# A change to a kernel

A Trainium2 kernel in raw Bass. Each change is traced through the code before it is run; then its result is given, and at the end why.

## The inputs

From the reference program:

~~~python
kernel_name = 'mk_flamingo_gated_d1_seqx_r8_214b67'
~~~

The reference program's inputs, by name, type and shape:

~~~text
x: float32 [32, 64, 256]
ctx_2048: float32 [32, 64, 256]
g_xattn: float32 [1]
g_ffn: float32 [1]
L0_xattn_Wq: float32 [512, 64]
L0_xattn_Wkv: float32 [1024, 64]
L0_xattn_Wout: float32 [64, 512]
L0_xattn_bout: float32 [64]
L0_ffn_gate_w: float32 [8, 256]
L0_ffn_w1: float32 [8, 128, 256]
L0_ffn_w2: float32 [8, 256, 128]
L0_ffn_w3: float32 [8, 128, 256]
L0_ffn_ws1: float32 [128, 256]
L0_ffn_ws2: float32 [256, 128]
L0_ffn_ws3: float32 [128, 256]
~~~

## The kernel

This version passes the check below. Parts that the changes do not touch are left out, as marked.

~~~python
from contextlib import ExitStack
import numpy as np
import concourse.bass as bass
from concourse import mybir
F32 = mybir.dt.float32
F32R = mybir.dt.float32r
ALU = mybir.AluOpType
ACT = mybir.ActivationFunctionType
AX = mybir.AxisListType
P = 128
B, C, N = 32, 64, 256
HEADS, DH = 8, 64
E_ROUTED, INTER = 8, 128
EXPERTS = E_ROUTED + 1
D = N
PAIRS = B // 2
JB = N // P
DB = D // P
EPS = 1e-5
CHUNK = 512
TILES = CHUNK // P
CHUNKS = B * C // CHUNK
W_COLS = EXPERTS * (2 * DB * INTER + D)
W_STEP = W_COLS // B
RING = ["G0", "G1", "U0", "G2", "G3", "S0", "S1", "S2", "S3", "U1", "S4", "S5", "S6", "S7"]
RN = len(RING)
K_ID, K_HEAD, K_PAIR, K_FOLD, K_DEN, K_RANK = 0, 128, 136, 648, 712, 776
K_COLS = 784
def constants():
    k = np.zeros((P, K_COLS), np.float32)
    k[:, K_ID:K_ID + P] = np.eye(P)
    for h in range(HEADS):
        k[C + h, K_HEAD + h] = 1
        row = 32 * (h % 4) + h // 4
        at = K_PAIR + P * (h // 2) + C * (h % 2)
        k[row, at:at + C] = 1
    k[:, K_FOLD:K_FOLD + C] = np.vstack([np.eye(C), np.eye(C)])
    k[:, K_DEN:K_DEN + 32] = 1
    k[:, K_DEN + 1] = 0
    k[:, K_DEN + 32 + 1] = 1
    k[:, K_RANK:K_RANK + E_ROUTED] = E_ROUTED - np.arange(E_ROUTED)
    return k
def need(eng, sem, value):
    if not isinstance(value, int) or value > 0:
        eng.wait_ge(sem, value)
def build(nc, x, ctx_in, g_xattn, g_ffn, wq, wk, wv, woT, bout, gateT, w_all, consts, out):
    with ExitStack() as stack:
        def sb(name, shape, dt=F32):
            return stack.enter_context(nc.sbuf_tensor(name, shape, dt))
        def bank(name):
            return stack.enter_context(nc.psum_tensor(name, [P, 512], F32))
        def sem(name):
            return stack.enter_context(nc.semaphore(name))
        kst = sb("kst", [P, K_COLS])
        ident_r = sb("ident_r", [P, P], F32R)
        pair_r = sb("pair_r", [P, HEADS // 2, P], F32R)
        mhl = sb("mhl", [P, HEADS, P], F32R)
        nhl = sb("nhl", [P, HEADS, C], F32R)
        gates = sb("gates", [P, 2])
        tg = sb("tg", [P, 2])
# ... lines 61 to 70 left out
        x1 = sb("x1", [P, PAIRS, D])
# ... lines 72 to 82 left out
        def attn_sb(name, shape, dt=F32):
            return attention.enter_context(nc.sbuf_tensor(name, shape, dt))
# ... lines 85 to 99 left out
        ex = [attn_sb(f"ex{h}", [P, JB, N]) for h in range(HEADS)]
        wq2, wk2, wv2 = (ex[h].rearrange("p b (k c) -> p (b k) c", c=2 * C).rearrange("p k (r c) -> p k r c", r=2) for h in range(3))
        wo = ex[3][:, 0, :].rearrange("p (k c) -> p k c", c=C)
        os_ = [attn_sb(f"os{q}", [P, HEADS // 2, N]) for q in range(2)]
        rz = attn_sb("rz", [P, N])
        rzh = attn_sb("rzh", [P, N], F32R)
        rzl = attn_sb("rzl", [P, N], F32R)
        acc = attn_sb("acc", [P, N])
        xr = attn_sb("xr", [P, N])
        ps = [bank("ps0"), bank("ps1")]
        pt = [bank("pt0"), bank("pt1")]
        po = [bank("po0"), bank("po1")]
        pz, pm = bank("pz"), bank("pm")
        setup_in = sem("setup_in")
        small_in = sem("small_in")
        w_in = [sem(f"w_in{q}") for q in range(2)]
        consts_done = sem("consts_done")
# ... lines 117 to 141 left out
        mt_done = sem("mt_done")
        st_done = sem("st_done")
        exp_done = sem("exp_done")
        av_done = sem("av_done")
        z_done = sem("z_done")
        os_done = sem("os_done")
        recip_done = sem("recip_done")
        rzh_done = sem("rzh_done")
        rzl_done = sem("rzl_done")
        rb_done = sem("rb_done")
        mul_done = sem("mul_done")
        add_done = sem("add_done")
        sum_done = sem("sum_done")
        y_done = sem("y_done")
        xr_done = sem("xr_done")
        res_done = sem("res_done")
        bnt_done = sem("bnt_done")
# ... lines 159 to 167 left out
        lg_done = sem("lg_done")
# ... lines 169 to 182 left out
        def body_loop(eng, step, finish):
            step(0, 0)
            step(0, 1)
            with eng.Fori(1, PAIRS - 1) as it:
                step(it, 0)
                step(it, 1)
            step(PAIRS - 1, 0)
            step(PAIRS - 1, 1)
            finish()
        def known(v, limit):
            return not isinstance(v, int) or v < limit
        block = attention.enter_context(nc.Block())
        @block.sync
        def _(sp):
            def load(b, q, b_after):
                need(sp, xn_done, b_after)
                for r in (0, C):
                    sp.dma_start(raw_x[q][r:r + C, :], x[bass.ds(b, 1), :, :].rearrange("o c n -> (o c) n")).then_inc(x_in[q], 16)
                need(sp, cl_done, b_after)
                for r in (0, C):
                    sp.dma_start(raw_c[q][r:r + C, :], ctx_in[bass.ds(b, 1), :, :].rearrange("o c n -> (o c) n")).then_inc(c_in[q], 16)
            for t, w in ((wq2, wq), (wk2, wk), (wv2, wv)):
                for r in range(2):
                    sp.dma_start(t[:, :, r, :], w.rearrange("(k p) c -> p k c", p=P)).then_inc(setup_in, 16)
            sp.dma_start(wo[:, :, :], woT.rearrange("(k p) c -> p k c", p=P)).then_inc(setup_in, 16)
            sp.dma_start(kst[:, :], consts).then_inc(setup_in, 16)
            load(0, 0, 0)
            load(1, 1, 0)
            for t, g in enumerate((g_xattn, g_ffn)):
                sp.dma_start(gates[:, t:t + 1], g.rearrange("(a o) -> a o", a=1).broadcast_to([P, 1])).then_inc(small_in, 16)
            for r in (0, C):
                sp.dma_start(bo[r:r + C, :], bout.rearrange("(c o) -> c o", o=1)).then_inc(small_in, 16)
            sp.dma_start(gate_t[:, :, :], gateT.rearrange("(k p) e -> p k e", p=P)).then_inc(small_in, 16)
            def step(it, p):
                s = 2 * it + p
                need(sp, wl_done, s - 1)
                sp.dma_start(w_raw[p][:, :], w_all[:, bass.ds(s * W_STEP, W_STEP)]).then_inc(w_in[p], 16)
                if known(s + 2, B):
                    load(s + 2, p, s + 1)
                if p == 0:
                    need(sp, res_done, 2 * it)
                    sp.dma_start(xr[:, :], x[bass.ds(2 * it, 2), :, :].rearrange("b c n -> (b c) n")).then_inc(xr_in, 16)
            body_loop(sp, step, lambda: None)
        @block.tensor
        def _(pe):
            pe.wait_ge(setup_in, 16 * 8)
            for h in range(HEADS):
                r, k = DH * (h % 2), h // 2
                pe.matmul(ps[h % 2][:, P * k:P * k + P], wk2[r:r + DH, k, :, :].rearrange("d r c -> d (r c)"),
                          wq2[r:r + DH, k, :, :].rearrange("d r c -> d (r c)"), start=True, stop=True)
            for h in range(HEADS):
                r, k = DH * (h % 2), h // 2
                mm = pe.matmul(pt[h % 2][:, C * k:C * k + C], wv2[r:r + DH, k, :, :].rearrange("d r c -> d (r c)"),
                               wo[r:r + DH, k, :], start=True, stop=True)
            mm.then_inc(mprod_done, 1)
            pe.wait_ge(mhl_done, 4)
            pe.wait_ge(consts_done, 3)
# ... lines 240 to 268 left out
            def max_rows(b, free_sem, free_at):
                need(pe, max_done, 8 * b + 8)
                need(pe, free_sem, free_at)
                for ib in range(JB):
                    mm = pe.matmul(pm[:, P * ib:P * ib + P], nmax[:, ib, :], ident_r[:, :], start=True, stop=True)
                mm.then_inc(mt_filled, 1)
            def scores(s, p, h):
                if h == 0:
                    need(pe, xl_done, s + 1)
                    need(pe, mt_done, s + 1)
                    need(pe, gs_done, 4 * s + 4)
                need(pe, exp_done, 8 * s + h - 1)
                for jb in range(JB):
                    js = slice(P * jb, P * jb + P)
                    pe.matmul(pt[h % 2][:, N * jb:N * jb + N], ghl[p][:, h, js], xh[p][:, :], start=True, stop=False)
                    mm = pe.matmul(pt[h % 2][:, N * jb:N * jb + N], ghs[p][:, h, js], xlm[p][:, :], start=False, stop=True)
                mm.then_inc(st_done, 1)
            def weighted(s, p, k):
                need(pe, exp_done, 8 * s + 2 * k + 2)
                need(pe, u_done, 2 * s + 2)
                need(pe, os_done, 4 * s + k - 1)
                for jb in range(JB):
                    for r in range(2):
                        h = 2 * k + r
                        mm = pe.matmul(po[k % 2][C * r:C * r + C, 0:N], u[p][:, jb, h, :], ex[h][:, jb, :],
                                       start=(jb == 0), stop=(jb == JB - 1))
                mm.then_inc(av_done, 1)
            def denominators(s, k):
                if k == 0:
                    need(pe, recip_done, s)
                for jb in range(JB):
                    for t in range(4):
                        mm = pe.matmul(pz[32 * t:32 * t + 32, 0:N], kst[:, K_DEN + 32 * k:K_DEN + 32 * k + 32],
                                       ex[4 * k + t][:, jb, :], start=(k == 0 and jb == 0), stop=(k == 1 and jb == JB - 1))
                mm.then_inc(z_done, 1)
            def spread(f, k):
                if k == 0:
                    need(pe, rzl_done, f + 1)
                    need(pe, mt_done, f + 2 if known(f + 1, B) else B)
                else:
                    need(pe, mul_done, 2 * f + 1)
                for r in range(2):
                    o = pm[:, N * r:N * r + N]
                    pe.matmul(o, pair_r[:, 2 * k + r, :], rzh[:, :], start=True, stop=False)
                    mm = pe.matmul(o, pair_r[:, 2 * k + r, :], rzl[:, :], start=False, stop=True)
                mm.then_inc(rb_done, 1)
            def fold(f, fp):
                need(pe, sum_done, f + 1)
                need(pe, mul_done, 2 * f + 2)
                pe.matmul(pm[C * fp:C * fp + C, 0:N], kst[:, K_FOLD:K_FOLD + C], acc[:, :], start=True, stop=True).then_inc(y_done, 1)
            def turn(pair, f):
                need(pe, xn2_done, pair + 1)
                need(pe, res_done, f + 1)
                for db in range(DB):
                    mm = pe.transpose(pm[:, P * db:P * db + P], xn2[:, P * db:P * db + P], kst[:, K_ID:K_ID + P])
                mm.then_inc(tr_done, 1)
            def route(pair):
                need(pe, xt_done, pair + 1)
                for db in range(DB):
                    mm = pe.matmul(pm[:, 0:E_ROUTED], xt[:, db, :], gate_t[:, db, :], start=(db == 0), stop=(db == DB - 1))
                mm.then_inc(lg_filled, 1)
            for use in RING:
                ring(use, 0, 0)
            max_rows(0, mhl_done, 0)
            def step(it, p):
# ... lines 334 to 338 left out
                def r(*uses):
                    if nxt:
                        for use in uses:
                            ring(use, n, q)
                scores(s, p, 0)
                r("G0")
                scores(s, p, 1)
                r("G1", "U0")
                scores(s, p, 2)
                r("G2")
                if fin:
                    spread(f, 0)
                scores(s, p, 3)
                r("G3")
                weighted(s, p, 0)
                if fin:
                    spread(f, 1)
                r("S0")
                scores(s, p, 4)
                r("S1")
                scores(s, p, 5)
                r("S2")
                weighted(s, p, 1)
                denominators(s, 0)
                r("S3", "U1")
                scores(s, p, 6)
                if fin:
                    fold(f, q)
                r("S4")
                scores(s, p, 7)
                r("S5")
                if tok:
                    turn(it - 1, f)
                weighted(s, p, 2)
                r("S6", "S7")
                if tok:
                    route(it - 1)
                weighted(s, p, 3)
                if nxt:
                    if tok:
                        max_rows(n, lg_done, it)
                    else:
                        max_rows(n, res_done, s)
                denominators(s, 1)
            def finish():
                spread(B - 1, 0)
                spread(B - 1, 1)
                fold(B - 1, 1)
                turn(PAIRS - 1, B - 1)
                route(PAIRS - 1)
            body_loop(pe, step, finish)
        @block.scalar
        def _(act):
            act.wait_ge(mprod_done, 1)
            for r in range(2):
                act.activation(mhl[:, r:HEADS:2, :], ps[r][:, :].rearrange("p (k c) -> p k c", c=P), ACT.Copy).then_inc(mhi_done, 1)
            for r in range(2):
                act.activation(nhl[:, r:HEADS:2, :], pt[r][:, 0:4 * C].rearrange("p (k c) -> p k c", c=C), ACT.Copy).then_inc(mhi_done, 1)
            act.wait_ge(small_in, 16 * 5)
            act.activation(tg[:, :], gates[:, :], ACT.Tanh).then_inc(tanh_done, 1)
            def g_high(b, q, i):
                need(act, ring_filled, RN * b + RING.index(f"G{i}") + 1)
                src = ps[RING.index(f"G{i}") % 2]
                act.activation(ghl[q][:, 2 * i:2 * i + 2, :].rearrange("p h j -> p (h j)"), src[:, :], ACT.Copy).then_inc(gh_done, 1)
                act.activation(ghs[q][0:C, 2 * i:2 * i + 2, :].rearrange("p h j -> p (h j)"), src[0:C, :], ACT.Copy).then_inc(gs_done, 1)
            def u_out(b, q, i):
                need(act, ring_filled, RN * b + RING.index(f"U{i}") + 1)
                act.activation(u[q][:, i, :, :].rearrange("p h c -> p (h c)"), ps[RING.index(f"U{i}") % 2][:, :], ACT.Copy).then_inc(u_done, 1)
            def expo(s, h):
                need(act, st_done, 8 * s + h + 1)
                need(act, z_done, 2 * s - 1 + h // 4)
                act.activation(ex[h][:, :, :].rearrange("p b i -> p (b i)"), pt[h % 2][:, :], ACT.Exp).then_inc(exp_done, 1)
            def sums_out(s, p, k):
                need(act, av_done, 4 * s + k + 1)
                if k == 0:
                    need(act, sum_done, s - 1)
                act.activation(os_[p][:, k, :], po[k % 2][:, 0:N], ACT.Copy).then_inc(os_done, 1)
            def rz_high(f):
                need(act, recip_done, f + 1)
                need(act, rb_done, 2 * f)
                act.activation(rzh[:, :], rz[:, :], ACT.Copy).then_inc(rzh_done, 1)
            def turned(pair):
                need(act, tr_done, pair + 1)
                need(act, lg_filled, pair)
                need(act, xtl_done, pair)
                act.activation(xt[:, :, :].rearrange("p b t -> p (b t)"), pm[:, 0:D], ACT.Copy).then_inc(xt_done, 1)
                need(act, xt_done, pair + 1)
                act.activation(xth[:, :, bass.ds(P * pair, P)], xt[:, :, :], ACT.Copy).then_inc(xth_done, 1)
            for i, use in enumerate(RING):
                if use[0] == "G":
# ... lines 429 to 431 left out
            def step(it, p):
                s, q = 2 * it + p, 1 - p
                n, f = s + 1, s - 1
                nxt = known(n, B)
                fin = not isinstance(s, int) or s > 0
                tok = p == 1 and (not isinstance(it, int) or it > 0)
                expo(s, 0)
                if nxt:
                    g_high(n, q, 0)
                expo(s, 1)
                if nxt:
                    g_high(n, q, 1)
                if fin:
                    rz_high(f)
                if nxt:
                    u_out(n, q, 0)
                expo(s, 2)
                if nxt:
                    g_high(n, q, 2)
                expo(s, 3)
                if nxt:
                    g_high(n, q, 3)
                sums_out(s, p, 0)
                expo(s, 4)
                expo(s, 5)
                sums_out(s, p, 1)
                if nxt:
                    u_out(n, q, 1)
                expo(s, 6)
                expo(s, 7)
                if tok:
                    turned(it - 1)
                sums_out(s, p, 2)
                sums_out(s, p, 3)
            def finish():
                rz_high(B - 1)
                turned(PAIRS - 1)
            body_loop(act, step, finish)
        @block.vector
        def _(dve):
            dve.memset(nmax[:, :, :].bitcast(F32), 0.0).then_inc(zero_done, 1)
            for q in range(2):
                dve.memset(xlm[q][C:P, :].bitcast(F32), 0.0).then_inc(zero_done, 1)
            dve.wait_ge(setup_in, 16 * 8)
            dve.tensor_scalar(ident_r[:, :], kst[:, K_ID:K_ID + P], 1.0, None, ALU.mult).then_inc(consts_done, 1)
            dve.tensor_scalar(pair_r[:, :, :].rearrange("p k m -> p (k m)"), kst[:, K_PAIR:K_PAIR + 4 * P], 1.0, None, ALU.mult).then_inc(consts_done, 1)
            def stats(b, q, i):
                need(dve, x_in[q], 32 * i)
                dve.bn_stats(bn6[q][:, :], raw_x[q][:, :]).then_inc(bn_done, 1)
            def aggregate(b, q):
                dve.bn_aggr(mv[q][:, :], bn6[q][:, :]).then_inc(stats_done, 1)
            def norm(b, q):
                need(dve, rstd_done, b + 1)
                need(dve, st_done, 8 * (b - 1))
                dve.tensor_scalar(xh[q][:, :], raw_x[q][:, :], mv[q][:, 0:1], rstd[q][:, 0:1], ALU.subtract, ALU.mult).then_inc(xh_done, 1)
                need(dve, xl_done, b)
                dve.tensor_scalar(xn[:, :], raw_x[q][0:C, :], mv[q][0:C, 0:1], rstd[q][0:C, 0:1], ALU.subtract, ALU.mult).then_inc(xn_done, 1)
# ... lines 489 to 504 left out
            def g_low(b, q, i):
                need(dve, gh_done, 4 * b + i + 1)
                lo = ghl[q][C:P, 2 * i:2 * i + 2, :].rearrange("p h j -> p (h j)")
                dve.tensor_tensor(lo, ps[RING.index(f"G{i}") % 2][C:P, :], lo.bitcast(F32), ALU.subtract).then_inc(gl_done, 1)
            def maxima(b, h):
                k = RING.index(f"S{h}")
                need(dve, ring_filled, RN * b + k + 1)
                dve.tensor_reduce(nmax[:, :, C + h], ps[k % 2][:, :].rearrange("p (b j) -> p b j", j=N), AX.X, ALU.max, negate=True).then_inc(max_done, 1)
            def max_in(b, q):
                need(dve, mt_filled, b + 1)
                dve.tensor_copy(xlm[q][C:C + HEADS, :], pm[C:C + HEADS, 0:N]).then_inc(mt_done, 1)
            def recip(f):
                need(dve, z_done, 2 * f + 2)
                need(dve, rzl_done, f)
                dve.reciprocal(rz[:, :], pz[:, 0:N]).then_inc(recip_done, 1)
            def divide(f, fp, k):
                need(dve, rb_done, 2 * f + k + 1)
                need(dve, os_done, 4 * f + 2 * k + 2)
                o = os_[fp][:, 2 * k:2 * k + 2, :].rearrange("p k i -> p (k i)")
                dve.tensor_tensor(o, o, pm[:, :], ALU.mult).then_inc(mul_done, 1)
            def residual(f, fp, pair):
                need(dve, y_done, f + 1)
                need(dve, xr_done, pair + 1)
                rows = slice(C * fp, C * fp + C)
                dve.scalar_tensor_tensor(out=x1[rows, pair, :] if isinstance(pair, int) else x1[rows, bass.ds(pair, 1), :].rearrange("p o d -> p (o d)"),
                                         in0=pm[rows, 0:N], scalar=tg[rows, 0:1], in1=xr[rows, :], op0=ALU.mult, op1=ALU.add).then_inc(res_done, 1)
            def x1_of(pair):
                return x1[:, bass.ds(pair, 1), :].rearrange("p o d -> p (o d)")
            def token_stats(pair):
                need(dve, res_done, 2 * pair + 2)
                dve.bn_stats(bn6t[:, :], x1_of(pair)).then_inc(bnt_done, 1)
            def token_aggregate():
                dve.bn_aggr(mvt[:, :], bn6t[:, :]).then_inc(statt_done, 1)
            def token_norm(pair):
                need(dve, rstdt_done, pair + 1)
                need(dve, tr_done, pair)
                dve.tensor_scalar(xn2[:, :], x1_of(pair), mvt[:, 0:1], rstdt[:, 0:1], ALU.subtract, ALU.mult).then_inc(xn2_done, 1)
            def logits_out(pair):
                need(dve, lg_filled, pair + 1)
                dve.tensor_copy(logit[:, bass.ds(pair, 1), :].rearrange("p o e -> p (o e)"), pm[:, 0:E_ROUTED]).then_inc(lg_done, 1)
            def weights_high(s, it, p):
                cols = bass.ds(s * W_STEP, W_STEP)
                need(dve, w_in[p], 16 * (it + 1))
                dve.tensor_scalar(w_hi[:, cols], w_raw[p][:, :], 1.0, None, ALU.mult).then_inc(wh_done, 1)
# ... lines 549 to 554 left out
            def step(it, p):
                s, q = 2 * it + p, 1 - p
                n, f = s + 1, s - 1
                nxt = known(n, B)
                fin = not isinstance(s, int) or s > 0
                late = not isinstance(it, int) or it > 0
                if nxt:
                    norm(n, q)
                if p == 1 and late:
                    token_norm(it - 1)
                if fin:
                    recip(f)
                if nxt:
                    for i in range(3):
                        g_low(n, q, i)
                if fin:
                    divide(f, q, 0)
                if nxt:
                    g_low(n, q, 3)
                if fin:
                    divide(f, q, 1)
                weights_high(s, it, p)
                if nxt:
                    for h in range(4):
                        maxima(n, h)
                if fin:
                    residual(f, q, it if p == 1 else it - 1)
                if p == 0 and late:
                    token_stats(it - 1)
                if known(s + 2, B):
                    stats(s + 2, p, it + 2)
                if nxt:
                    maxima(n, 4)
                if p == 0 and late:
                    need(dve, bnt_done, it)
                if known(s + 2, B):
                    need(dve, bn_done, s + 3)
                if nxt:
                    maxima(n, 5)
                if p == 0 and late:
                    token_aggregate()
                if known(s + 2, B):
                    aggregate(s + 2, p)
                if nxt:
                    for h in range(6, 8):
                        maxima(n, h)
                if p == 1 and late:
                    logits_out(it - 1)
                if nxt:
                    max_in(n, q)
            def finish():
                recip(B - 1)
                divide(B - 1, 1, 0)
                divide(B - 1, 1, 1)
                residual(B - 1, 1, PAIRS - 1)
                token_stats(PAIRS - 1)
                need(dve, bnt_done, PAIRS)
                token_aggregate()
                token_norm(PAIRS - 1)
                logits_out(PAIRS - 1)
            body_loop(dve, step, finish)
        @block.gpsimd
        def _(pool):
# ... lines 618 to 620 left out
            def rstd_of(b, q):
                need(pool, stats_done, b + 1)
                need(pool, xn_done, b - 1)
                pool.tensor_tensor(ve[q][:, :], mv[q][:, 1:2], eps[:, :], ALU.add).then_inc(ve_done, 1)
                need(pool, ve_done, b + 1)
                pool.tensor_tensor(rstd[q][:, :], ve[q][:, :], minus_half[:, :], ALU.pow).then_inc(rstd_done, 1)
            def split_context(b, q, i):
                need(pool, c_in[q], 32 * i)
                need(pool, ring_filled, RN * (b - 2) + RING.index("U1") + 1)
                pool.tensor_tensor(ch[q][:, :], raw_c[q][:, :], zero[:, :].broadcast_to([P, N]), ALU.add).then_inc(ch_done, 1)
                need(pool, ch_done, b + 1)
                pool.tensor_tensor(cl[q][:, :], raw_c[q][:, :], ch[q][:, :].bitcast(F32), ALU.subtract).then_inc(cl_done, 1)
            def x_low(b, q):
                need(pool, xn_done, b + 1)
                need(pool, st_done, 8 * (b - 1))
                pool.tensor_tensor(xlm[q][0:C, :], xn[:, :], xh[q][0:C, :].bitcast(F32), ALU.subtract).then_inc(xl_done, 1)
            pool.wait_ge(zero_done, 6)
            split_context(0, 0, 1)
            rstd_of(0, 0)
            rstd_of(1, 1)
            x_low(0, 0)
            split_context(1, 1, 1)
            pool.wait_ge(tg_done, 1)
            def rz_low(f):
                need(pool, rzh_done, f + 1)
                pool.tensor_tensor(rzl[:, :], rz[:, :], rzh[:, :].bitcast(F32), ALU.subtract).then_inc(rzl_done, 1)
            def add_heads(f, fp):
                need(pool, mul_done, 2 * f + 2)
                o = os_[fp]
                pool.tensor_tensor(o[:, 0:2, :].rearrange("p k i -> p (k i)"), o[:, 0:2, :].rearrange("p k i -> p (k i)"),
                                   o[:, 2:4, :].rearrange("p k i -> p (k i)"), ALU.add).then_inc(add_done, 1)
                need(pool, add_done, f + 1)
                need(pool, y_done, f)
                pool.tensor_tensor(acc[:, :], o[:, 0, :], o[:, 1, :], ALU.add).then_inc(sum_done, 1)
            def weights_low(s, p):
                cols = bass.ds(s * W_STEP, W_STEP)
                need(pool, wh_done, s + 1)
                pool.tensor_tensor(w_lo[:, cols], w_raw[p][:, :], w_hi[:, cols].bitcast(F32), ALU.subtract).then_inc(wl_done, 1)
            def residual_x(it):
                need(pool, xr_in, 16 * (it + 1))
                pool.tensor_tensor(xr[:, :], xr[:, :], tgb[:, :].broadcast_to([P, N]), ALU.add).then_inc(xr_done, 1)
            def token_rstd(pair):
                need(pool, statt_done, pair + 1)
                pool.tensor_tensor(vet[:, :], mvt[:, 1:2], eps[:, :], ALU.add).then_inc(vet_done, 1)
                need(pool, vet_done, pair + 1)
                need(pool, xn2_done, pair)
                pool.tensor_tensor(rstdt[:, :], vet[:, :], minus_half[:, :], ALU.pow).then_inc(rstdt_done, 1)
            def token_low(pair):
                cols = bass.ds(P * pair, P)
                need(pool, xth_done, pair + 1)
                pool.tensor_tensor(xtl[:, :, cols], xt[:, :, :], xth[:, :, cols].bitcast(F32), ALU.subtract).then_inc(xtl_done, 1)
            def step(it, p):
                s, q = 2 * it + p, 1 - p
                n, f = s + 1, s - 1
                fin = not isinstance(s, int) or s > 0
                late = not isinstance(it, int) or it > 0
                if known(n, B):
                    x_low(n, q)
                if p == 1:
                    residual_x(it)
                if fin:
                    rz_low(f)
                    add_heads(f, q)
                weights_low(s, p)
                if known(s + 2, B):
                    split_context(s + 2, p, it + 2)
                if p == 0 and late:
                    token_rstd(it - 1)
                if known(s + 2, B):
                    rstd_of(s + 2, p)
                if p == 1 and late:
                    token_low(it - 1)
            def finish():
                rz_low(B - 1)
                add_heads(B - 1, 1)
                token_rstd(PAIRS - 1)
                token_low(PAIRS - 1)
            body_loop(pool, step, finish)
        attention.close()
        experts = stack.enter_context(ExitStack())
        def ffn_sb(name, shape, dt=F32):
            return experts.enter_context(nc.sbuf_tensor(name, shape, dt))
# ... lines 703 to 708 left out
        hs = [ffn_sb(f"hs{q}", [P, CHUNK]) for q in range(2)]
# ... lines 710 to 712 left out
        UNITS = 2 * EXPERTS
        LAG = 2
# ... lines 715 to 719 left out
        def _(sp):
            o_rows = out.rearrange("b c n -> (b c) n")
            with sp.Fori(0, CHUNKS // 2) as it:
                for half in range(2):
                    sp.wait_ge(y2_done, 2 * (UNITS * it + EXPERTS * (half + 1)))
                    for t in range(TILES):
                        tile = (2 * it + half) * TILES + t
                        sp.dma_start(o_rows[bass.ds(tile * P, P), :], x1[:, bass.ds(tile, 1), :].rearrange("p o d -> p (o d)")).then_inc(out_done, 16)
            sp.wait_ge(out_done, 16 * PAIRS)
# ... lines 729 to 764 left out
        def _(act):
            act.wait_ge(rt_done, 2)
            act.activation(score[:, :, :], left[:, :, :], ACT.Exp).then_inc(rexp_done, 1)
            with act.Fori(0, CHUNKS // 2) as it:
                for j in range(UNITS + 1):
                    if j < UNITS:
                        k = UNITS * it + j
                        act.wait_ge(hu_filled, k + 1)
                        if j >= 2:
                            act.wait_ge(hs_done, k - 1)
                        act.activation(th[j % 2][:, :], ps[j % 2][:, :], ACT.Tanh, scale=0.5).then_inc(th_done, 1)
                    if j >= 1:
                        k, r = UNITS * it + j - 1, (j - 1) % 3
                        act.wait_ge(g_done, k + 1)
                        if j - 1 >= 3:
                            act.wait_ge(y2_filled, 2 * (k - 2))
                        act.activation(gh[r][:, :], g[r][:, :], ACT.Copy).then_inc(ghi_done, 1)
# ... lines 782 to 784 left out
            def small(ins):
                ins.then_inc(rt_done, 1)
                n[0] += 1
                dve.wait_ge(rt_done, n[0])
# ... lines 789 to 833 left out
        def _(pool):
            with pool.Fori(0, CHUNKS // 2) as it:
                for j in range(UNITS):
                    k, r = UNITS * it + j, j % 3
                    pool.wait_ge(ghi_done, k + 1)
                    if j >= 3:
                        pool.wait_ge(y2_filled, 2 * (k - 2))
                    pool.tensor_tensor(gl[r][:, :], g[r][:, :], gh[r][:, :].bitcast(F32), ALU.subtract).then_inc(glo_done, 1)
def kernel(**inputs):
    from concourse import bacc
    from concourse.bass_utils import run_bass_kernel_spmd
    def get(name):
        return np.ascontiguousarray(inputs[name])
# ... lines 847 to 859 left out
    args = [nc.dram_tensor(k, a.shape, mybir.dt.from_np(a.dtype), kind="ExternalInput").ap() for k, a in arrays.items()]
    out = nc.dram_tensor("out", (B, C, N), F32, kind="ExternalOutput").ap()
# ... lines 862 to 865 left out
~~~

## The check

Each version is built for the chip and then run in the instruction-level simulator with its race detector on. The run must end, and the outputs must be finite and agree with the reference within bounds. A version can fail by a data race, a semaphore race, a deadlock, NaN or inf, wrong values, a read of memory that it has not written, or a refusal by the build. The simulator fills memory that was never written with NaN and refuses most reads of bytes that still belong to an earlier tile. The race detector takes semaphore waits and drains, with what follows from them, as order. Queue order serves between TensorE's matmuls and transposes, except in the row-tile case below; on another engine it does not order a compute instruction's write after an earlier compute instruction's read, whatever the distance. It also counts as data races, when nothing orders them, two engines on one PSUM bank and 32-partition quadrant, reads included; two matmuls from different row tiles of one tiling mode into one bank and quadrant; and two Pool instructions in which different Q7 cores both read or both write the same 16 partitions, the cores being counted from each operand's start partition. A wait on an engine's compute instruction covers its earlier compute instructions. Most reads of SBUF or PSUM bytes last written under another tensor's name are refused, padding included.

## Change 1, to the kernel above

~~~diff
--- before.py
+++ after.py
@@ -22,10 +22,11 @@
 CHUNKS = B * C // CHUNK
 W_COLS = EXPERTS * (2 * DB * INTER + D)
 W_STEP = W_COLS // B
-RING = ["G0", "G1", "U0", "G2", "G3", "S0", "S1", "S2", "S3", "U1", "S4", "S5", "S6", "S7"]
+RING = ["G0", "G1", "G2", "S0", "G3", "S1", "S2", "S3", "S4", "S5", "S6", "U0", "S7", "U1"]
 RN = len(RING)
-K_ID, K_HEAD, K_PAIR, K_FOLD, K_DEN, K_RANK = 0, 128, 136, 648, 712, 776
-K_COLS = 784
+K_ID, K_HEAD, K_FOLD, K_DEN, K_RANK, K_LOW, K_PAIR = 0, 128, 136, 200, 264, 272, 273
+K_KEPT = K_PAIR
+K_COLS = K_PAIR + HEADS // 2 * P
 def constants():
     k = np.zeros((P, K_COLS), np.float32)
     k[:, K_ID:K_ID + P] = np.eye(P)
@@ -33,11 +34,14 @@
         k[C + h, K_HEAD + h] = 1
         row = 32 * (h % 4) + h // 4
         at = K_PAIR + P * (h // 2) + C * (h % 2)
-        k[row, at:at + C] = 1
+        k[row, at:at + C] = k[row + 2, at:at + C] = 1
     k[:, K_FOLD:K_FOLD + C] = np.vstack([np.eye(C), np.eye(C)])
     k[:, K_DEN:K_DEN + 32] = 1
-    k[:, K_DEN + 1] = 0
-    k[:, K_DEN + 32 + 1] = 1
+    for row in (1, 3):
+        k[:, K_DEN + row] = 0
+        k[:, K_DEN + 32 + row] = 1
+    for t in range(4):
+        k[32 * t + 2:32 * t + 4, K_LOW] = -1
     k[:, K_RANK:K_RANK + E_ROUTED] = E_ROUTED - np.arange(E_ROUTED)
     return k
 def need(eng, sem, value):
@@ -51,7 +55,7 @@
             return stack.enter_context(nc.psum_tensor(name, [P, 512], F32))
         def sem(name):
             return stack.enter_context(nc.semaphore(name))
-        kst = sb("kst", [P, K_COLS])
+        kst = sb("kst", [P, K_KEPT])
         ident_r = sb("ident_r", [P, P], F32R)
         pair_r = sb("pair_r", [P, HEADS // 2, P], F32R)
         mhl = sb("mhl", [P, HEADS, P], F32R)
@@ -100,11 +104,13 @@
         ex = [attn_sb(f"ex{h}", [P, JB, N]) for h in range(HEADS)]
         wq2, wk2, wv2 = (ex[h].rearrange("p b (k c) -> p (b k) c", c=2 * C).rearrange("p k (r c) -> p k r c", r=2) for h in range(3))
         wo = ex[3][:, 0, :].rearrange("p (k c) -> p k c", c=C)
+        k_pair = ex[4].rearrange("p b i -> p (b i)")
+        ez = [attn_sb(f"ez{t}", [P, N]) for t in range(4)]
         os_ = [attn_sb(f"os{q}", [P, HEADS // 2, N]) for q in range(2)]
         rz = attn_sb("rz", [P, N])
         rzh = attn_sb("rzh", [P, N], F32R)
-        rzl = attn_sb("rzl", [P, N], F32R)
-        acc = attn_sb("acc", [P, N])
+        rzc = attn_sb("rzc", [P, N], F32R)
+        acc = [attn_sb(f"acc{q}", [P, N]) for q in range(2)]
         xr = attn_sb("xr", [P, N])
         ps = [bank("ps0"), bank("ps1")]
         pt = [bank("pt0"), bank("pt1")]
@@ -147,7 +153,8 @@
         os_done = sem("os_done")
         recip_done = sem("recip_done")
         rzh_done = sem("rzh_done")
-        rzl_done = sem("rzl_done")
+        rzc_done = sem("rzc_done")
+        ez_done = sem("ez_done")
         rb_done = sem("rb_done")
         mul_done = sem("mul_done")
         add_done = sem("add_done")
@@ -205,7 +212,8 @@
                 for r in range(2):
                     sp.dma_start(t[:, :, r, :], w.rearrange("(k p) c -> p k c", p=P)).then_inc(setup_in, 16)
             sp.dma_start(wo[:, :, :], woT.rearrange("(k p) c -> p k c", p=P)).then_inc(setup_in, 16)
-            sp.dma_start(kst[:, :], consts).then_inc(setup_in, 16)
+            sp.dma_start(kst[:, :], consts[:, 0:K_KEPT]).then_inc(setup_in, 16)
+            sp.dma_start(k_pair, consts[:, K_PAIR:K_COLS]).then_inc(setup_in, 16)
             load(0, 0, 0)
             load(1, 1, 0)
             for t, g in enumerate((g_xattn, g_ffn)):
@@ -219,13 +227,13 @@
                 sp.dma_start(w_raw[p][:, :], w_all[:, bass.ds(s * W_STEP, W_STEP)]).then_inc(w_in[p], 16)
                 if known(s + 2, B):
                     load(s + 2, p, s + 1)
-                if p == 0:
-                    need(sp, res_done, 2 * it)
+                if p == 1:
+                    need(sp, res_done, it)
                     sp.dma_start(xr[:, :], x[bass.ds(2 * it, 2), :, :].rearrange("b c n -> (b c) n")).then_inc(xr_in, 16)
             body_loop(sp, step, lambda: None)
         @block.tensor
         def _(pe):
-            pe.wait_ge(setup_in, 16 * 8)
+            pe.wait_ge(setup_in, 16 * 9)
             for h in range(HEADS):
                 r, k = DH * (h % 2), h // 2
                 pe.matmul(ps[h % 2][:, P * k:P * k + P], wk2[r:r + DH, k, :, :].rearrange("d r c -> d (r c)"),
@@ -294,31 +302,28 @@
                                        start=(jb == 0), stop=(jb == JB - 1))
                 mm.then_inc(av_done, 1)
             def denominators(s, k):
+                need(pe, ez_done, 8 * s + 4 * k + 4)
                 if k == 0:
                     need(pe, recip_done, s)
-                for jb in range(JB):
-                    for t in range(4):
-                        mm = pe.matmul(pz[32 * t:32 * t + 32, 0:N], kst[:, K_DEN + 32 * k:K_DEN + 32 * k + 32],
-                                       ex[4 * k + t][:, jb, :], start=(k == 0 and jb == 0), stop=(k == 1 and jb == JB - 1))
+                for t in range(4):
+                    mm = pe.matmul(pz[32 * t:32 * t + 32, 0:N], kst[:, K_DEN + 32 * k:K_DEN + 32 * k + 32],
+                                   ez[t][:, :], start=(k == 0), stop=(k == 1))
                 mm.then_inc(z_done, 1)
-            def spread(f, k):
-                if k == 0:
-                    need(pe, rzl_done, f + 1)
-                    need(pe, mt_done, f + 2 if known(f + 1, B) else B)
-                else:
-                    need(pe, mul_done, 2 * f + 1)
+            def spread(f, k, free_sem, free_at):
+                need(pe, rzc_done, f + 1)
+                need(pe, free_sem, free_at)
                 for r in range(2):
-                    o = pm[:, N * r:N * r + N]
-                    pe.matmul(o, pair_r[:, 2 * k + r, :], rzh[:, :], start=True, stop=False)
-                    mm = pe.matmul(o, pair_r[:, 2 * k + r, :], rzl[:, :], start=False, stop=True)
+                    mm = pe.matmul(pm[:, N * r:N * r + N], pair_r[:, 2 * k + r, :], rzc[:, :], start=True, stop=True)
                 mm.then_inc(rb_done, 1)
-            def fold(f, fp):
-                need(pe, sum_done, f + 1)
-                need(pe, mul_done, 2 * f + 2)
-                pe.matmul(pm[C * fp:C * fp + C, 0:N], kst[:, K_FOLD:K_FOLD + C], acc[:, :], start=True, stop=True).then_inc(y_done, 1)
-            def turn(pair, f):
+            def fold(pair, free_sem, free_at):
+                need(pe, sum_done, 2 * pair + 2)
+                need(pe, free_sem, free_at)
+                for r in range(2):
+                    mm = pe.matmul(pm[C * r:C * r + C, 0:N], kst[:, K_FOLD:K_FOLD + C], acc[r][:, :], start=True, stop=True)
+                mm.then_inc(y_done, 1)
+            def turn(pair, free_sem, free_at):
                 need(pe, xn2_done, pair + 1)
-                need(pe, res_done, f + 1)
+                need(pe, free_sem, free_at)
                 for db in range(DB):
                     mm = pe.transpose(pm[:, P * db:P * db + P], xn2[:, P * db:P * db + P], kst[:, K_ID:K_ID + P])
                 mm.then_inc(tr_done, 1)
@@ -340,51 +345,57 @@
                     if nxt:
                         for use in uses:
                             ring(use, n, q)
+                if fin:
+                    weighted(f, q, 2)
                 scores(s, p, 0)
                 r("G0")
                 scores(s, p, 1)
-                r("G1", "U0")
+                r("G1")
+                if fin:
+                    weighted(f, q, 3)
+                if tok:
+                    fold(it - 1, mt_done, s + 1)
                 scores(s, p, 2)
                 r("G2")
                 if fin:
-                    spread(f, 0)
+                    denominators(f, 1)
                 scores(s, p, 3)
-                r("G3")
+                r("S0", "G3")
                 weighted(s, p, 0)
-                if fin:
-                    spread(f, 1)
-                r("S0")
+                r("S1")
                 scores(s, p, 4)
-                r("S1")
+                r("S2")
                 scores(s, p, 5)
-                r("S2")
+                r("S3")
+                if fin:
+                    spread(f, 0, *((res_done, it) if tok else (mt_done, s + 1)))
+                r("S4")
                 weighted(s, p, 1)
+                if fin:
+                    spread(f, 1, mul_done, 2 * f + 1)
                 denominators(s, 0)
-                r("S3", "U1")
                 scores(s, p, 6)
-                if fin:
-                    fold(f, q)
-                r("S4")
+                r("S5")
                 scores(s, p, 7)
-                r("S5")
-                if tok:
-                    turn(it - 1, f)
-                weighted(s, p, 2)
-                r("S6", "S7")
+                r("S6", "U0")
+                if tok:
+                    turn(it - 1, mul_done, 2 * f + 2)
+                r("S7", "U1")
                 if tok:
                     route(it - 1)
-                weighted(s, p, 3)
                 if nxt:
                     if tok:
                         max_rows(n, lg_done, it)
                     else:
-                        max_rows(n, res_done, s)
-                denominators(s, 1)
+                        max_rows(n, mul_done, 2 * f + 2)
             def finish():
-                spread(B - 1, 0)
-                spread(B - 1, 1)
-                fold(B - 1, 1)
-                turn(PAIRS - 1, B - 1)
+                weighted(B - 1, 1, 2)
+                weighted(B - 1, 1, 3)
+                denominators(B - 1, 1)
+                spread(B - 1, 0, lg_done, PAIRS - 1)
+                spread(B - 1, 1, mul_done, 2 * B - 1)
+                fold(PAIRS - 1, mul_done, 2 * B)
+                turn(PAIRS - 1, res_done, PAIRS)
                 route(PAIRS - 1)
             body_loop(pe, step, finish)
         @block.scalar
@@ -406,7 +417,8 @@
                 act.activation(u[q][:, i, :, :].rearrange("p h c -> p (h c)"), ps[RING.index(f"U{i}") % 2][:, :], ACT.Copy).then_inc(u_done, 1)
             def expo(s, h):
                 need(act, st_done, 8 * s + h + 1)
-                need(act, z_done, 2 * s - 1 + h // 4)
+                need(act, av_done, 4 * (s - 1) + h // 2 + 1)
+                need(act, ez_done, 8 * (s - 1) + h + 1)
                 act.activation(ex[h][:, :, :].rearrange("p b i -> p (b i)"), pt[h % 2][:, :], ACT.Exp).then_inc(exp_done, 1)
             def sums_out(s, p, k):
                 need(act, av_done, 4 * s + k + 1)
@@ -415,7 +427,7 @@
                 act.activation(os_[p][:, k, :], po[k % 2][:, 0:N], ACT.Copy).then_inc(os_done, 1)
             def rz_high(f):
                 need(act, recip_done, f + 1)
-                need(act, rb_done, 2 * f)
+                need(act, rzc_done, f)
                 act.activation(rzh[:, :], rz[:, :], ACT.Copy).then_inc(rzh_done, 1)
             def turned(pair):
                 need(act, tr_done, pair + 1)
@@ -435,35 +447,38 @@
                 nxt = known(n, B)
                 fin = not isinstance(s, int) or s > 0
                 tok = p == 1 and (not isinstance(it, int) or it > 0)
+                def g_(i):
+                    if nxt:
+                        g_high(n, q, i)
+                if fin:
+                    sums_out(f, q, 2)
                 expo(s, 0)
-                if nxt:
-                    g_high(n, q, 0)
+                g_(0)
                 expo(s, 1)
-                if nxt:
-                    g_high(n, q, 1)
+                g_(1)
+                if fin:
+                    sums_out(f, q, 3)
+                expo(s, 2)
+                g_(2)
+                expo(s, 3)
+                g_(3)
                 if fin:
                     rz_high(f)
-                if nxt:
-                    u_out(n, q, 0)
-                expo(s, 2)
-                if nxt:
-                    g_high(n, q, 2)
-                expo(s, 3)
-                if nxt:
-                    g_high(n, q, 3)
                 sums_out(s, p, 0)
                 expo(s, 4)
                 expo(s, 5)
                 sums_out(s, p, 1)
+                expo(s, 6)
+                expo(s, 7)
+                if nxt:
+                    u_out(n, q, 0)
+                if tok:
+                    turned(it - 1)
                 if nxt:
                     u_out(n, q, 1)
-                expo(s, 6)
-                expo(s, 7)
-                if tok:
-                    turned(it - 1)
-                sums_out(s, p, 2)
-                sums_out(s, p, 3)
             def finish():
+                sums_out(B - 1, 1, 2)
+                sums_out(B - 1, 1, 3)
                 rz_high(B - 1)
                 turned(PAIRS - 1)
             body_loop(act, step, finish)
@@ -472,9 +487,9 @@
             dve.memset(nmax[:, :, :].bitcast(F32), 0.0).then_inc(zero_done, 1)
             for q in range(2):
                 dve.memset(xlm[q][C:P, :].bitcast(F32), 0.0).then_inc(zero_done, 1)
-            dve.wait_ge(setup_in, 16 * 8)
+            dve.wait_ge(setup_in, 16 * 9)
             dve.tensor_scalar(ident_r[:, :], kst[:, K_ID:K_ID + P], 1.0, None, ALU.mult).then_inc(consts_done, 1)
-            dve.tensor_scalar(pair_r[:, :, :].rearrange("p k m -> p (k m)"), kst[:, K_PAIR:K_PAIR + 4 * P], 1.0, None, ALU.mult).then_inc(consts_done, 1)
+            dve.tensor_scalar(pair_r[:, :, :].rearrange("p k m -> p (k m)"), k_pair, 1.0, None, ALU.mult).then_inc(consts_done, 1)
             def stats(b, q, i):
                 need(dve, x_in[q], 32 * i)
                 dve.bn_stats(bn6[q][:, :], raw_x[q][:, :]).then_inc(bn_done, 1)
@@ -515,23 +530,27 @@
                 dve.tensor_copy(xlm[q][C:C + HEADS, :], pm[C:C + HEADS, 0:N]).then_inc(mt_done, 1)
             def recip(f):
                 need(dve, z_done, 2 * f + 2)
-                need(dve, rzl_done, f)
+                need(dve, rzc_done, f)
                 dve.reciprocal(rz[:, :], pz[:, 0:N]).then_inc(recip_done, 1)
+            def rz_split(f):
+                need(dve, rzh_done, f + 1)
+                need(dve, rb_done, 2 * f)
+                dve.scalar_tensor_tensor(out=rzc[:, :], in0=rzh[:, :].bitcast(F32), scalar=kst[:, K_LOW:K_LOW + 1], in1=rz[:, :],
+                                         op0=ALU.mult, op1=ALU.add).then_inc(rzc_done, 1)
             def divide(f, fp, k):
                 need(dve, rb_done, 2 * f + k + 1)
                 need(dve, os_done, 4 * f + 2 * k + 2)
                 o = os_[fp][:, 2 * k:2 * k + 2, :].rearrange("p k i -> p (k i)")
                 dve.tensor_tensor(o, o, pm[:, :], ALU.mult).then_inc(mul_done, 1)
-            def residual(f, fp, pair):
-                need(dve, y_done, f + 1)
+            def residual(pair):
+                need(dve, y_done, pair + 1)
                 need(dve, xr_done, pair + 1)
-                rows = slice(C * fp, C * fp + C)
-                dve.scalar_tensor_tensor(out=x1[rows, pair, :] if isinstance(pair, int) else x1[rows, bass.ds(pair, 1), :].rearrange("p o d -> p (o d)"),
-                                         in0=pm[rows, 0:N], scalar=tg[rows, 0:1], in1=xr[rows, :], op0=ALU.mult, op1=ALU.add).then_inc(res_done, 1)
+                dve.scalar_tensor_tensor(out=x1_of(pair), in0=pm[:, 0:N], scalar=tg[:, 0:1], in1=xr[:, :],
+                                         op0=ALU.mult, op1=ALU.add).then_inc(res_done, 1)
             def x1_of(pair):
                 return x1[:, bass.ds(pair, 1), :].rearrange("p o d -> p (o d)")
             def token_stats(pair):
-                need(dve, res_done, 2 * pair + 2)
+                need(dve, res_done, pair + 1)
                 dve.bn_stats(bn6t[:, :], x1_of(pair)).then_inc(bnt_done, 1)
             def token_aggregate():
                 dve.bn_aggr(mvt[:, :], bn6t[:, :]).then_inc(statt_done, 1)
@@ -558,55 +577,60 @@
                 nxt = known(n, B)
                 fin = not isinstance(s, int) or s > 0
                 late = not isinstance(it, int) or it > 0
+                tok = p == 1 and late
+                def m(*hs):
+                    if nxt:
+                        for h in hs:
+                            maxima(n, h)
                 if nxt:
                     norm(n, q)
-                if p == 1 and late:
-                    token_norm(it - 1)
+                    g_low(n, q, 0)
+                    g_low(n, q, 1)
+                if tok:
+                    residual(it - 1)
+                    token_stats(it - 1)
+                if nxt:
+                    g_low(n, q, 2)
+                if tok:
+                    need(dve, bnt_done, it)
+                m(0)
+                if tok:
+                    token_aggregate()
                 if fin:
                     recip(f)
                 if nxt:
-                    for i in range(3):
-                        g_low(n, q, i)
-                if fin:
-                    divide(f, q, 0)
-                if nxt:
                     g_low(n, q, 3)
-                if fin:
-                    divide(f, q, 1)
-                weights_high(s, it, p)
-                if nxt:
-                    for h in range(4):
-                        maxima(n, h)
-                if fin:
-                    residual(f, q, it if p == 1 else it - 1)
-                if p == 0 and late:
-                    token_stats(it - 1)
+                m(1)
+                if fin:
+                    rz_split(f)
+                m(2)
                 if known(s + 2, B):
                     stats(s + 2, p, it + 2)
-                if nxt:
-                    maxima(n, 4)
-                if p == 0 and late:
-                    need(dve, bnt_done, it)
+                m(3)
+                if fin:
+                    divide(f, q, 0)
                 if known(s + 2, B):
                     need(dve, bn_done, s + 3)
-                if nxt:
-                    maxima(n, 5)
-                if p == 0 and late:
-                    token_aggregate()
+                m(4)
                 if known(s + 2, B):
                     aggregate(s + 2, p)
-                if nxt:
-                    for h in range(6, 8):
-                        maxima(n, h)
-                if p == 1 and late:
+                if fin:
+                    divide(f, q, 1)
+                if tok:
+                    token_norm(it - 1)
+                m(5)
+                weights_high(s, it, p)
+                m(6, 7)
+                if tok:
                     logits_out(it - 1)
                 if nxt:
                     max_in(n, q)
             def finish():
                 recip(B - 1)
+                rz_split(B - 1)
                 divide(B - 1, 1, 0)
                 divide(B - 1, 1, 1)
-                residual(B - 1, 1, PAIRS - 1)
+                residual(PAIRS - 1)
                 token_stats(PAIRS - 1)
                 need(dve, bnt_done, PAIRS)
                 token_aggregate()
@@ -641,17 +665,19 @@
             x_low(0, 0)
             split_context(1, 1, 1)
             pool.wait_ge(tg_done, 1)
-            def rz_low(f):
-                need(pool, rzh_done, f + 1)
-                pool.tensor_tensor(rzl[:, :], rz[:, :], rzh[:, :].bitcast(F32), ALU.subtract).then_inc(rzl_done, 1)
-            def add_heads(f, fp):
+            def add_keys(s, h):
+                need(pool, exp_done, 8 * s + h + 1)
+                if h % 4 == 0:
+                    need(pool, z_done, 2 * s + h // 4)
+                pool.tensor_tensor(ez[h % 4][:, :], ex[h][:, 0, :], ex[h][:, 1, :], ALU.add).then_inc(ez_done, 1)
+            def add_heads(f, fp, folded):
                 need(pool, mul_done, 2 * f + 2)
                 o = os_[fp]
                 pool.tensor_tensor(o[:, 0:2, :].rearrange("p k i -> p (k i)"), o[:, 0:2, :].rearrange("p k i -> p (k i)"),
                                    o[:, 2:4, :].rearrange("p k i -> p (k i)"), ALU.add).then_inc(add_done, 1)
                 need(pool, add_done, f + 1)
-                need(pool, y_done, f)
-                pool.tensor_tensor(acc[:, :], o[:, 0, :], o[:, 1, :], ALU.add).then_inc(sum_done, 1)
+                need(pool, y_done, folded)
+                pool.tensor_tensor(acc[fp][:, :], o[:, 0, :], o[:, 1, :], ALU.add).then_inc(sum_done, 1)
             def weights_low(s, p):
                 cols = bass.ds(s * W_STEP, W_STEP)
                 need(pool, wh_done, s + 1)
@@ -674,25 +700,36 @@
                 n, f = s + 1, s - 1
                 fin = not isinstance(s, int) or s > 0
                 late = not isinstance(it, int) or it > 0
+                tok = p == 1 and late
+                if fin:
+                    for h in range(6, 8):
+                        add_keys(f, h)
                 if known(n, B):
                     x_low(n, q)
-                if p == 1:
-                    residual_x(it)
-                if fin:
-                    rz_low(f)
-                    add_heads(f, q)
-                weights_low(s, p)
+                add_keys(s, 0)
+                if p == 0 and late:
+                    residual_x(it - 1)
+                add_keys(s, 1)
                 if known(s + 2, B):
                     split_context(s + 2, p, it + 2)
-                if p == 0 and late:
+                if tok:
                     token_rstd(it - 1)
+                add_keys(s, 2)
+                weights_low(s, p)
+                add_keys(s, 3)
+                if fin:
+                    add_heads(f, q, it if p == 1 else it - 1)
                 if known(s + 2, B):
                     rstd_of(s + 2, p)
-                if p == 1 and late:
+                for h in range(4, 6):
+                    add_keys(s, h)
+                if tok:
                     token_low(it - 1)
             def finish():
-                rz_low(B - 1)
-                add_heads(B - 1, 1)
+                for h in range(6, 8):
+                    add_keys(B - 1, h)
+                residual_x(PAIRS - 1)
+                add_heads(B - 1, 1, PAIRS - 1)
                 token_rstd(PAIRS - 1)
                 token_low(PAIRS - 1)
             body_loop(pool, step, finish)
~~~

### Trace

1. Hunks in order.
- RING is reordered: G0 0, G1 1, G2 2, S0 3, G3 4, S1 5, S2 6, S3 7, S4 8, S5 9, S6 10, U0 11, S7 12, U1 13. Constant offsets move, K_LOW is new, K_PAIR sits last at 273, and kst shrinks to 273 columns.
- `constants()`: pair rows +2, denominator columns 1 and 3, and -1 in K_LOW.
- Buffers: `k_pair` is a view of ex[4]; ez[0..3] are new; rzc replaces rzl; acc is doubled. Semaphores: rzc_done and ez_done.
- SP: nine setup DMAs; xr is loaded at p == 1 after `res_done` it.
- PE: denominators read ez; spread uses one product; fold is once per pair; weighted k=2,3 and denominators k=1 move to the next step; the step order is new.
- ACT: new expo waits, and reordered g_high, u_out and sums_out.
- DVE: rz_split, a pair-wide residual, and a new step order.
- Pool: add_keys is new, rz_low is gone, add_heads takes `folded`, and the step order is new.

2. Setup counts. The weights take 3*2 DMAs, then wo, kst and k_pair give 9, and both printed waits ask for 16 * 9. k_pair has 512 columns, as does `consts[:, 273:785]`. The expo(0,4) write over ex[4] follows PE's `consts_done` wait through st_done, so the pair_r read comes first.

3. Does the constant algebra hold? In quadrant t, pz rows 1 and 3 sum head 4+t, and the other rows sum head t. rz_split leaves rz rounded in rows 0 and 1, and rz - rzh in rows 2 and 3. pair_r adds row and row+2, so the high and low parts recombine. K_DEN spans 200..263, K_RANK 264..271, K_LOW 272, with no overlap. All operands of rz_split are SBUF with matching partitions.

4. Are ex and ez reused safely? expo(s,h) waits for av_done 4(s-1)+h//2+1 and ez_done 8(s-1)+h+1, which cover both readers of the earlier ex[h]. add_keys waits z_done 2s at h=0 and 2s+1 at h=4, covering the denominators that read ez before. u[q] is rewritten after expo(s,7), which waited av_done 4s, so weighted(f,3) is over.

5. Order on pm. For p=1: max_in(s), fold on mt_done s+1, residual, spread 0 on res_done it, divide, spread 1 on mul_done 2f+1, turn on mul_done 2f+2, turned, route on xt_done, logits_out, max_rows on lg_done it. Each writer waits for the last reader. For p=0 the fold and turn drop out, and the mt and mul waits close the gaps.

6. rz, rzh and rzc. recip(f) waits rzc_done f, rz_high waits rzc_done f, and rz_split waits rb_done 2f. Each write therefore follows the reads of the previous round.

7. xr. The DMA for pair it waits res_done it, residual_x(it-1) waits xr_in 16*it, and residual(it-1) waits xr_done it. The counts agree.

8. Can the new step orders block? Take s=0, n=1, where fin and tok are false and nxt is true. PE in order: scores 0, G0, scores 1, G1, scores 2, G2, scores 3, S0, G3, weighted(0,0), S1, scores 4, S2, scores 5, S3, S4, weighted(0,1), `denominators(s, 0)`, scores 6, `r("S5")`. The denominators call begins with `need(pe, ez_done, 8 * s + 4 * k + 4)`, that is ez_done >= 4. That value needs add_keys(0,0) to add_keys(0,3), since each increments once.

9. Pool at s=0: x_low(1), add_keys(0,0), add_keys(0,1), split_context(2), add_keys(0,2), `weights_low(s, p)`, then add_keys(0,3). weights_low begins with `need(pool, wh_done, s + 1)`, so wh_done >= 1. While that wait is unmet, ez_done stands at 3.

10. Who raises wh_done? The only printed increment is in weights_high on DVE. In the DVE step it now follows `m(5)`: norm, g_low 0..3 with m(0), m(1), then m(2), stats, m(3), m(4), aggregate, `m(5)`, `weights_high(s, it, p)`. maxima(1,5) waits ring_filled RN * 1 + 9 + 1 = 24.

11. Who fills use 24? The prologue fills 14; then for n=1, G0..S4 in RING order are indices 0..8, reaching 23 at S4. The 24th is S5, issued by PE after denominators(0,0). PE waits for ez_done 4, Pool for wh_done 1, DVE for ring_filled 24, and PE alone can supply it. The cycle closes.

12. Could anything open it? In the previous code weights_high stood before all maxima, and denominators did not wait for Pool at all. In the new code, DVE and Pool instructions behind an unmet wait in their own stream do not run: the Trainium skill gives each engine its own instruction stream, with strict FIFO for the VectorE and GpSimdE queues. Apart from its matmuls and their increment, the left-out part of ring can only add waits, and lines 489 to 504 and 549 to 554 hold the unseen prologue of DVE. Even with an extra wh_done there, every middle trip has the same three-way order, and s=1 would ask for one more.

13. Does an earlier stop or fault come first? Up to that point at s=0, expo 0..3 need only st_done, since their av and ez targets are at most 0. Denominators(0,0) has no recip wait, as recip_done 0 is skipped. Pool's z_done 0 wait is likewise skipped. ACT proceeds to expo(0,5) and sums_out(0,1). Nothing printed misbehaves earlier; the unseen lines of ring, kernel and step are not relied on.

14. Forecast: the cycle is certain on every schedule in the very first batch. PE at denominators(0,0), Pool at weights_low(0) and DVE at maxima(1,5) wait for each other for ever. The waits on pm, ex, ez, rz and xr held in steps 4 to 7, so no race is expected ahead of the hang.

Verdict before the run: it deadlocks (chance of passing: 3 in 100).

### Result

The version deadlocked.

~~~text
DeadlockException: Deadlock detected!
simulate(): machine quiescent with 41 timeline(s) still parked — deadlock:
  core 0 I-1403: parked on SemWait { wait: SyncWait { sync_type: semaphore, id: 133, ant_name: Some("st_done"), wait_mode: sem_ge_imm, wait_value: Some(7), wait_reg: None }, receive_overhead_ns: 8 }
  core 0 I-1933: parked on SemWait { wait: SyncWait { sync_type: semaphore, id: 125, ant_name: Some("ring_filled"), wait_mode: sem_ge_imm, wait_value: Some(24), wait_reg: None }, receive_overhead_ns: 7 }
[cut]
~~~

## Trying a fix

Steps 9 to 11 found this fault. The cut message's ring_filled 24 is DVE's maxima(1,5) wait, which keeps weights_high(0) from running; st_done 7 is ACT's expo(0,6), starved because PE stands at denominators(0,0). The repair needs wh_done raised before a wait on S5.

~~~diff
--- before.py
+++ after.py
@@ -619,6 +619,6 @@
                 if tok:
                     token_norm(it - 1)
+                weights_high(s, it, p)
                 m(5)
-                weights_high(s, it, p)
                 m(6, 7)
                 if tok:
~~~

weights_high now needs only work that PE supplies before denominators(s,0): S4 and spread(f,1). The token_rstd that token_norm awaits stands before weights_low on Pool, and w_raw arrives from SP independently. Pool then reaches add_keys(s,3), and PE reaches S5. No count or buffer changes. The remaining risk is a later fault hidden by the hang, above all in the left-out ring waits or the expert phase. Chance of passing: 85 in 100.

The patched version passed the check.

The run confirms that raising `wh_done` ahead of the wait on S5 ends the hang, and no later fault shows; nothing was run on a chip. The patch cures the fault. It adds no wait and keeps the rest of the change, giving up only the place of `weights_high` behind `m(5)`. A place further forward, such as before `m(2)`, would by the code also do, with fewer waits ahead of it. The try says that the repair needs `wh_done` before a wait on S5, which is too narrow. By the code, `weights_low(s, p)` moved behind `add_keys(s, 3)` on Pool would also open the cycle, since `ez_done` would then reach 4 without `wh_done` (not run).

## Why change 1 failed

An increment that another engine awaits must not stand, in its own in-order stream, behind a wait that can end only after that other engine has passed its wait, whether directly or through further engines. Here Pool awaits `wh_done`, and the wait ahead of it ends only when PE fills S5, which PE does only after Pool has passed its own wait. Before the change two things protected these lines: `weights_high` stood before all maxima, and the denominators had no `ez_done` wait.

The rule comes from the code's waits and each engine's in-order stream. The Trainium skill names an unsatisfiable set of semaphore waits as a cause of hangs, so a chip would be expected to hang too (not run).

The trace in hindsight. The forecast was right. Step 11 decided it, joining steps 8 to 10. Step 13 has ACT pass `expo(0,5)` and `sums_out(0,1)`, and the message agrees: ACT is parked at the very next wait.

Step 12 is too wide in "denominators did not wait for Pool at all". The old call had no direct Pool wait, but `need(pe, recip_done, s)` led through `recip` to `rzl_done`, which Pool raised. Its fallback on an extra `wh_done` is also false: one extra increment in the prologue would put the count one ahead for good. `weights_high` of step 0 would then bring it to the 2 that s=1 asks for, and the cycle would stay open on every trip.

Step 2 leans on the third increment of `consts_done`, which is left out. Steps 12 and 13 leave open the unseen lines of ring and DVE; the hang shows that they do not break the cycle at the first trip, and the pass of the patched version shows that they close no other.

To carry over. When a change adds a wait on another engine's counter or moves an increment later in its stream, list for each engine what stands ahead of the awaited increment, on the first trip and on a middle one. Then follow the waits from engine to engine and look for a cycle, however many engines it passes through.
